# A change to a kernel

A Trainium2 kernel in raw Bass for eight cores. Each change is traced through the code before it is run; then its result is given, and at the end why.

## The inputs

From the reference program:

~~~python
kernel_name = 'mk_seq_preln_d1_jaxref_1024_325dd4'
def setup_inputs(seed: int = 0):
    np.random.seed(seed)
    _w = jnp.asarray
    def _L0_attn_setup():
        import jax, jax.numpy as jnp
        import numpy as np
        DIM = 1024
        HEADS = 16
        GROUPS = 4
        DIM_HEAD = 64
        INNER = HEADS * DIM_HEAD
        KV_DIM = 2 * DIM_HEAD * GROUPS
        B, N = (4, 2048)
        EPS = 1e-06
        def _layernorm(x, scale, bias, eps=EPS):
            mu = jnp.mean(x, axis=-1, keepdims=True)
            var = jnp.mean(jnp.square(x - mu), axis=-1, keepdims=True)
            return (x - mu) * jax.lax.rsqrt(var + eps) * scale + bias
        key = jax.random.key(seed)
        ks = jax.random.split(key, 10)
        lecun = lambda k, shape: jax.random.normal(k, shape, jnp.float32) * (1.0 / np.sqrt(shape[0]))
        return {'x': jax.random.normal(ks[0], (B, N, DIM), jnp.float32), 'ln_scale': jnp.ones((DIM,), jnp.float32), 'ln_bias': jnp.zeros((DIM,), jnp.float32), 'Wq': lecun(ks[1], (DIM, INNER)), 'Wkv': lecun(ks[2], (DIM, KV_DIM)), 'qn_scale': jnp.ones((DIM_HEAD,), jnp.float32), 'qn_bias': jnp.zeros((DIM_HEAD,), jnp.float32), 'kn_scale': jnp.ones((DIM_HEAD,), jnp.float32), 'kn_bias': jnp.zeros((DIM_HEAD,), jnp.float32), 'Wout': lecun(ks[3], (INNER, DIM))}
    _L0_attn_in = _L0_attn_setup()
    def _L0_ffn_setup():
        import jax, jax.numpy as jnp
        import numpy as np
        EMBED_DIM = 1024
        HIDDEN = 4 * EMBED_DIM
        BATCH, SEQ = (4, 4096)
        EPS = 1e-05
        def _quant_weight(w):
            s = jnp.clip(jnp.mean(jnp.abs(w)), EPS, None)
            wq = jnp.clip(jnp.round(w / s), -1.0, 1.0) * s
            return w + jax.lax.stop_gradient(wq - w)
        def _quant_act(x):
            scale = 127.0 / jnp.clip(jnp.max(jnp.abs(x), axis=-1, keepdims=True), EPS, None)
            xq = jnp.clip(jnp.round(x * scale), -128.0, 127.0) / scale
            return x + jax.lax.stop_gradient(xq - x)
        def _bitlinear(x, w):
            return jnp.einsum('bsi,oi->bso', _quant_act(x), _quant_weight(w))
        key = jax.random.key(seed)
        k1, k2, k3 = jax.random.split(key, 3)
        x = jax.random.normal(k1, (BATCH, SEQ, EMBED_DIM), dtype=jnp.float32)
        w1 = jax.random.normal(k2, (HIDDEN, EMBED_DIM), dtype=jnp.float32) * (1.0 / np.sqrt(EMBED_DIM))
        w2 = jax.random.normal(k3, (EMBED_DIM, HIDDEN), dtype=jnp.float32) * (1.0 / np.sqrt(HIDDEN))
        return {'x': x, 'w1': w1, 'w2': w2}
    _L0_ffn_in = _L0_ffn_setup()
    _d = {
        "L0_attn_x": _L0_attn_in["x"],
        "L0_attn_ln_scale": _L0_attn_in["ln_scale"],
        "L0_attn_ln_bias": _L0_attn_in["ln_bias"],
        "L0_attn_Wq": _L0_attn_in["Wq"],
        "L0_attn_Wkv": _L0_attn_in["Wkv"],
        "L0_attn_qn_scale": _L0_attn_in["qn_scale"],
        "L0_attn_qn_bias": _L0_attn_in["qn_bias"],
        "L0_attn_kn_scale": _L0_attn_in["kn_scale"],
        "L0_attn_kn_bias": _L0_attn_in["kn_bias"],
        "L0_attn_Wout": _L0_attn_in["Wout"],
        "L0_ffn_w1": _L0_ffn_in["w1"],
        "L0_ffn_w2": _L0_ffn_in["w2"],
    }
    _x0 = _d["L0_attn_x"]
    _d["L0_attn_x"] = jax.random.normal(jax.random.fold_in(jax.random.key(seed), 1), (16, 2048, 1024), dtype=_x0.dtype)
    del _x0
    return _d
~~~

## The kernel

This version passes the check below. Parts that the changes do not touch are left out, as marked.

~~~python
import numpy as np
import ml_dtypes
from contextlib import ExitStack
import concourse.bass as bass
import concourse.mybir as mybir
from concourse.bass_utils import run_bass_kernel_spmd
from concourse.alu_op_type import AluOpType as OP
F32 = mybir.dt.float32
BF16 = mybir.dt.bfloat16
F16 = mybir.dt.float16
F8 = mybir.dt.float8e4
AF = mybir.ActivationFunctionType
AX = mybir.AxisListType
NSEQ, N, D, NH, NG, DH, HID = 2, 2048, 1024, 16, 4, 64, 4096
NT = NSEQ * N // 128
NB = NSEQ * N // 512
RND = 1536.0
TABLES = "natural_log_exp_and_others"
SLOTS = {"SG": 6, "SH": 4, "LK": 8, "LX": 4, "LAO": 2, "OUT": 4, "SPL": 4}
DMA = ("CONST", "SG", "SH", "LK", "LX", "LAO", "AOS", "OUT", "SPL", "LXT", "WRO", "WRQ", "WQS", "WOS")
TILES = {1: (0, 2), 2: (2, 6), 3: (6, 10), 4: (10, 14), 5: (14, 18), 6: (18, 22), 7: (22, 26), 8: (26, 32)}
STAGE = {2: 3, 3: 7, 4: 11, 5: 15, 6: 19}
FIRST = 36
PE_JOBS = ("XT", "KV", "KT", "Q", "QT", "AT", "WO", "YT", "F1", "HT", "F2", "WS")
def by_act(m, r):
    return r % 2 == 1 and (m == 1 or r < 10)
def chunk(j):
    return 10 + j if j < 6 else j - 6
class Plan:
    def __init__(self):
        self.order = {e: [] for e in ("pe", "act", "dve", "pool", "sp")}
        self.count = {}
        self.value = {}
        self.bank = {}
        self.due = []
        self.now = 0
    def put(self, engine, kind, *ix):
        name = kind + (str(ix[-1] % SLOTS[kind]) if kind in SLOTS else "")
        self.count[name] = self.count.get(name, 0) + 1
        self.value[(kind, *ix)] = (name, self.count[name] * (16 if kind in DMA else 1))
        self.order[engine].append((kind, *ix))
        if kind in PE_JOBS:
            self.bank[(kind, *ix)] = len(self.bank)
    def at(self, delay, engine, kind, *ix):
        self.due.append((self.now + delay, engine, kind, *ix))
    def flush(self, until=None):
        left = []
        for k, (when, *job) in enumerate(self.due):
            if until is not None and tuple(until) in self.value:
                left = left + self.due[k:]
                break
            if when <= self.now or until is not None:
                self.put(*job)
            else:
                left.append((when, *job))
        self.due = left
    def need(self, *job):
        if job not in self.value:
            self.flush(until=job)
        assert job in self.value, job
def make_plan():
    pl = Plan()
    put, at = pl.put, pl.at
    def lk(b):
        for T in range(4 * b, 4 * b + 4):
            put("sp", "LK", T)
    def bn(b):
        for T in range(4 * b, 4 * b + 4):
            put("dve", "BN", T)
    def x_in(b):
        lk(b)
        bn(b)
    def tick():
        pl.now += 1
        pl.flush()
    def x_norm(b):
        put("act", "RX", b)
        if b < 4:
            put("dve", "NM", b)
        for T in range(4 * b, 4 * b + 4):
            put("act" if b < 4 else "dve", "XN", T)
    def xt(b, j):
        put("pe", "XT", b, j)
        put("act" if b < 4 else "dve", "XTE", b, j)
    def kv(T):
        put("pe", "KV", T)
        put("act", "KVE", T)
        put("pool", "KSQ", T)
        if T % 4:
            put("dve", "KRD", T - 1)
    def k_hat(b):
        if b > 0:
            put("sp", "SPL", b)
        put("dve", "KRD", 4 * b + 3)
        put("act", "RK", b)
        for T in range(4 * b, 4 * b + 4):
            put("pool", "KN", T)
    def kt(b):
        put("pe", "KT", b)
        put("dve", "KTE", b)
    def q(T, h):
        if T >= 2:
            pl.need("QN", T - 2)
        put("pe", "Q", T, h)
        put("dve", "QE", T, h)
        if h == 1:
            put("pool", "QSQ", T)
            at(2, "dve", "QRD", T)
            at(3, "act", "RQ", T)
            at(4, "dve", "QN", T)
    def qt(T):
        pl.need("QN", T)
        put("pe", "QT", T)
        put("dve", "QTE", T)
    def lao(T):
        put("sp", "LAO", T)
    def at_(T):
        put("pe", "AT", T)
        put("dve", "ATE", T)
    def wo(T, h):
        pl.need("LX", T)
        if T and h == 0:
            pl.need("YQ", T - 1)
        put("pe", "WO", T, h)
        put("dve", "WOE", T, h)
        if h == 1:
            put("dve", "BN3", T)
            at(2, "act", "R3", T)
            at(3, "dve", "YQ", T)
    def yt(T):
        pl.need("YQ", T)
        put("pe", "YT", T)
        put("dve", "YTE", T)
    def f1(T, n):
        if T and n == 0:
            pl.need("HQ", T - 1)
        put("pe", "F1", T, n)
        put("dve", "F1E", T, n)
        if n == 7:
            at(1, "act", "GEL", T)
            at(2, "dve", "HQ", T)
    def ht(T, j):
        pl.need("HQ", T)
        put("pe", "HT", T, j)
        put("dve", "HTE", T, j)
    def f2(T, h, k):
        if k == 0:
            put("pe", "F2", T, h)
        else:
            pl.order["pe"].append(("F2+", T, h, k))
        if k == 3:
            put("dve", "F2E", T, h)
            if h == 1:
                put("sp", "OUT", T)
                if T + 4 < NT:
                    at(1, "sp", "LX", T + 4)
    def F1(T):
        return [(2.0, f1, T, n) for n in range(8)]
    def F2(T):
        return [(2.0, f2, T, h, k) for h in (0, 1) for k in range(4)]
    def HT(T):
        return [(0.6, ht, T, j) for j in range(4)]
    def Q(T):
        return [(2.0, q, T, h) for h in (0, 1)]
    def WO(T):
        return [(2.0, wo, T, h) for h in (0, 1)]
    def sg_user(i):
        if i < 2:
            return ("dve", "WKC", i)
        if i < 6:
            return ("pool", "WQC", i - 2)
        if i < 10:
            return ("act", "WOC", i - 6)
        if i < 42:
            m, r = 1 - (i - 10) // 16, (i - 10) % 16
            return ("act", "WA", m, r) if by_act(m, r) else ("dve", "WD", m, r)
        return ("dve", "WT", 0, i - 42)
    def weights(i):
        if i < 58:
            job = sg_user(i)
            if job[1] == "WQC":
                put("dve", "WQM", job[2])
            put(*job)
            if job[1] == "WQC" and job[2] == 3:
                put("sp", "WQS", 0)
            if job[1] == "WOC" and job[2] == 3:
                put("sp", "WOS", 0)
            if i in (25, 41):
                put("pe", "WS", job[2])
                put("dve", "WSE", job[2])
        else:
            put("dve", "WT", 1, i - 58)
        if 6 <= i < 37 or 43 <= i < 53:
            put("sp", "SG", i + 5)
        if 55 <= i < 71:
            put("sp", "SH", i - 55)
    put("pool", "ONES", 0)
    x_in(0)
    put("sp", "CONST", 0)
    x_norm(0)
    put("dve", "BND", 0)
    put("act", "BNA", 0)
# ... lines 203 to 221 left out
    for T in range(4):
# ... lines 223 to 232 left out
    for j in range(4):
        xt(2, j)
    weights(3)
    x_norm(3)
    k_hat(1)
    weights(4)
    weights(5)
    kv(8)
    kv(9)
    kt(1)
    kv(10)
    kv(11)
    put("sp", "SG", 8)
    put("sp", "SG", 9)
    put("sp", "SG", 10)
    xt(3, 0)
    q(0, 0)
    xt(3, 1)
    q(0, 1)
    tick()
    xt(3, 2)
    q(1, 0)
    tick()
    xt(3, 3)
    k_hat(2)
    tick()
    q(1, 1)
    tick()
    kv(12)
    qt(0)
    kv(13)
    tick()
    kt(2)
    q(2, 0)
    kv(14)
    tick()
    q(2, 1)
    kv(15)
    tick()
    qt(1)
    k_hat(3)
    tick()
    q(3, 0)
    tick()
    q(3, 1)
    tick()
    qt(2)
    kt(3)
    lk(4)
    tick()
    tick()
    tick()
    qt(3)
    bn(4)
    stream = 6
    for p in range(NB + 1):
        jobs = []
        if p == 0:
            for b in range(4, 8):
                jobs += [(0.0, x_norm, b)]
                if b < 7:
                    jobs += [(0.0, x_in, b + 1)]
                jobs += [(0.6, xt, b, 0), (0.6, xt, b, 1)]
                if b > 4:
                    jobs += [(0.0, k_hat, b - 1)]
                jobs += [(0.6, xt, b, 2), (0.6, xt, b, 3)]
                if b > 4:
                    jobs += [(0.6, kt, b - 1)]
                jobs += [(2.0, kv, T) for T in range(4 * b, 4 * b + 4)]
            jobs += [(0.0, k_hat, 7)]
        A = 4 * (p + 1)
        if p < 2:
            jobs += [(0.0, put, "sp", "LXT", p + 1)]
            jobs += Q(A) + [(0.6, kt, 7)] * (p == 0) + Q(A + 1) + [(0.6, qt, A)] + Q(A + 2) + [(0.6, qt, A + 1)] + Q(A + 3)
            jobs += [(0.6, qt, A + 2), (0.6, qt, A + 3)]
            if p == 1:
                jobs += [(0.0, put, "sp", "WRO", 1), (0.0, lao, 0), (0.0, lao, 1)]
                jobs += [(0.0, put, "sp", "LX", t) for t in range(4)]
                jobs += [(0.0, None)]
        if p:
            for T in range(*TILES[p]):
                if T == 0:
                    jobs += [(0.6, at_, 0)] + WO(0)
                jobs += [(0.6, yt, T)]
                if T + 1 < NT:
                    jobs += [(0.6, at_, T + 1)] + WO(T + 1)
                stage = STAGE.get(p) == T
                if stage:
                    jobs += [(0.0, put, "sp", "WRQ", p), (0.0, put, "sp", "LXT", p + 1)]
                jobs += F1(T)
                if stage:
                    jobs += HT(T - 1) + Q(A) + Q(A + 1) + Q(A + 2) + [(0.6, qt, A)] + Q(A + 3)
                    jobs += [(0.0, put, "sp", "WRO", p), (0.6, qt, A + 1), (0.6, qt, A + 2)] + F2(T - 1)[:4] + [(0.6, qt, A + 3)]
                    jobs += [(0.0, lao, T + 2)] + F2(T - 1)[4:]
                else:
                    if T + 2 < NT:
                        jobs += [(0.0, lao, T + 2)]
                    if T:
                        jobs += HT(T - 1) + F2(T - 1)
            if p == NB:
                jobs += HT(NT - 1) + F2(NT - 1)
        total = sum(j[0] for j in jobs)
        pos, spent, granted = 0, 0.0, 0.0
        bonus = 5.0
        base = (total - (TILES[p][1] - TILES[p][0]) * bonus if 0 < p < NB else total) / 64
        hold = [k for k, j in enumerate(jobs) if j[1] is None]
        if hold:
            early = sum(j[0] for j in jobs[:hold[0]])
            base, then = early / (FIRST - 4), (total - early - bonus) / (64 - FIRST)
        for k in range(64):
            pl.now += 1
            gelu = any(d[2] == "GEL" and d[0] <= pl.now for d in pl.due)
            pl.flush()
            if hold and k == FIRST:
                jobs.pop(hold[0])
                base, granted = then, spent
            while stream < min(74, 6 + (68 * (64 * p + k)) // (64 + FIRST)):
                weights(stream)
                stream += 1
            granted += base + (bonus if gelu and 0 < p < NB else 0.0)
            mid = spent if 1 < p < NB and k == 0 else (spent + granted) / 2
            last = k == 63
            if p < NB:
                i = 128 * p + 2 * k
                for kt2 in (i, i + 1):
                    put("pe", "S", kt2)
                    put("act", "EXP", kt2)
            while pos < len(jobs) and jobs[pos][1] and spent + jobs[pos][0] / 2 < mid:
                cost, fn, *args = jobs[pos]
                fn(*args)
                spent += cost
                pos += 1
            if p < NB or (p == NB and k == 0):
                for kt2 in (128 * p + 2 * k - 2, 128 * p + 2 * k - 1):
                    if kt2 >= 0:
# ... lines 368 to 370 left out
                        if kt2 % 128 == 127:
                            put("sp", "AOS", kt2 // 128)
            while pos < len(jobs) and jobs[pos][1] and (last or spent + jobs[pos][0] / 2 < granted):
                cost, fn, *args = jobs[pos]
                fn(*args)
                spent += cost
                pos += 1
        assert pos == len(jobs)
# ... lines 379 to 382 left out
    def __init__(self, q, plan, sems):
        self.q, self.plan, self.sems, self.passed = q, plan, sems, {}
    def wait_ge(self, *job):
        name, value = self.plan.value[job]
        if self.passed.get(name, 0) < value:
            self.q.wait_ge(self.sems[name], value)
            self.passed[name] = value
def build_program(detect_races=True):
# ... lines 391 to 394 left out
    x_in = nc.dram_tensor("x", [NSEQ * N, D], F32, kind="ExternalInput").ap()
    wq_in = nc.dram_tensor("wq", [D, D], F32, kind="ExternalInput").ap()
    wkv_in = nc.dram_tensor("wkv", [D, 512], F32, kind="ExternalInput").ap()
    wout_in = nc.dram_tensor("wout", [D, D], F32, kind="ExternalInput").ap()
    w1t_in = nc.dram_tensor("w1t", [D, HID], F32, kind="ExternalInput").ap()
    w2t_in = nc.dram_tensor("w2t", [HID, D], F32, kind="ExternalInput").ap()
    ln2_in = nc.dram_tensor("ln2", [128, 16], F32, kind="ExternalInput").ap()
    qkn_in = nc.dram_tensor("qkn", [128, 4], F32, kind="ExternalInput").ap()
    qkr_in = nc.dram_tensor("qkr", [128, 256], F32, kind="ExternalInput").ap()
    idb_in = nc.dram_tensor("idb", [128, 128], BF16, kind="ExternalInput").ap()
    idh_in = nc.dram_tensor("idh", [128, 128], F16, kind="ExternalInput").ap()
    ones_in = nc.dram_tensor("ones", [128, 128], F32, kind="ExternalInput").ap()
    y_out = nc.dram_tensor("y", [NSEQ * N, D], F32, kind="ExternalOutput").ap()
    scr_x = nc.dram_tensor("scr_x", [NB, 128, 4096], BF16).ap()
    scr_ao = nc.dram_tensor("scr_ao", [NB, 128, 4096], BF16).ap()
    scr_wq = nc.dram_tensor("scr_wq", [128, 8192], BF16).ap()
    scr_wo = nc.dram_tensor("scr_wo", [128, 8192], BF16).ap()
    def sb(name, width, dt):
        return es.enter_context(nc.sbuf_tensor(name, [128, width], dt))[:]
    W1f = sb("W1", 8 * HID, F8)
    W1 = W1f.rearrange("p (c w) -> p c w", w=HID)
    WOB = W1f.bitcast(BF16)[:, 8192:16384]
    W2f = sb("W2", 32 * D, F8)
    W2 = W2f.rearrange("p (c w) -> p c w", w=D)
    WR = sb("WR", 8192, BF16)
    WRc = WR.rearrange("p (c w) -> p c w", w=D)
    K = sb("K", 2 * 2 * N, BF16).rearrange("p (s g n) -> p s g n", s=2, g=2)
    V = sb("V", 2 * 4 * 16 * 65, BF16).rearrange("p (s g k d) -> p s g k d", s=2, g=4, k=16)
    QB = [sb(f"QB{i}", 4096, BF16) for i in range(2)]
    QBc = [a.rearrange("p (c w) -> p c w", w=512) for a in QB]
    WKV = QBc[1]
    Pf = sb("P", 4 * 1024, BF16)
    P = Pf.rearrange("p (k w) -> p k w", w=1024)
    AOf = sb("AO", 4 * 1024, BF16)
    AO = AOf.rearrange("p (t w) -> p t w", w=1024)
    XS = sb("XS", 2 * 1024, F32).rearrange("p (k w) -> p k w", w=1024)
    XSb = XS.rearrange("p k w -> p (k w)").bitcast(BF16)
    AOL = XSb[:, 0:2048].rearrange("p (k w) -> p k w", w=1024)
    AOT = XSb[:, 2048:4096].rearrange("p (k c w) -> p k c w", k=2, c=8)
    XQ = sb("XQ", 1024, F32)
    X2 = sb("X2", 4 * 1024, F32).rearrange("p (k w) -> p k w", w=1024)
    XC = sb("XC", 1024, F32)
    YB = sb("YB", 1024, F32)
    YQ = YB.bitcast(F16)[:, 0:1024]
    YT = YB.bitcast(BF16)[:, 1024:2048].rearrange("p (c w) -> p c w", w=128)
    KR = YB.rearrange("p (k w) -> p k w", w=256)
    KS = XC.rearrange("p (k w) -> p k w", w=256)
    H = sb("H", HID, F32)
    HQ = sb("HQ", HID, F16)
    XN = HQ.bitcast(BF16).rearrange("p (t w) -> p t w", w=1024)
    HT = sb("HT", HID, BF16)
    HTc = HT.rearrange("p (c w) -> p c w", w=128)
    XT = [a.rearrange("p (c w) -> p c w", w=512) for a in (QB[0], HT, Pf, HT, XSb, HT, XSb, HT)]
    SG = [W2f.bitcast(F32)[:, 2048 * k:2048 * k + 2048] for k in range(4)] + \
        [H[:, 2048 * k:2048 * k + 2048] for k in range(2)]
    SH = [SG[4], SG[5], HQ.bitcast(F32), HT.bitcast(F32)]
    XK = [X2[:, k] for k in range(4)] + [W1f.bitcast(F32)[:, 1024 * k:1024 * k + 1024] for k in range(4)]
    QH = sb("QH", 2 * 1024, BF16).rearrange("p (k w) -> p k w", w=1024)
    KH = XC.bitcast(BF16)[:, 1024:2048].rearrange("p (t w) -> p t w", w=256)
# ... lines 454 to 460 left out
    def col(name, width):
        cols[name] = sb("s_" + name, width, F32)
        return cols[name]
# ... lines 464 to 469 left out
    mvx = col("mvx", 2 * NT)
    rx = col("rx", NT)
    nmx = col("nmx", 16)
# ... lines 473 to 487 left out
    PS = es.enter_context(nc.psum_tensor("PS", [128, 2 * 1024], F32))[:].rearrange("p (k w) -> p k w", w=1024)
    PV = es.enter_context(nc.psum_tensor("PV", [128, 1024], F32))[:]
    PA = es.enter_context(nc.psum_tensor("PA", [128, 1024], F32))[:]
    PVr = PV.rearrange("p (r w) -> p r w", w=512)
    def bank(dt, *job):
        k = pl.bank[job] % 2
        return PA[:, 512 * k:512 * k + 512] if dt == F32 else \
            PA.bitcast(dt)[:, 1024 * k:1024 * k + 1024]
    CONSUMER = {"XT": "XTE", "KV": "KVE", "KT": "KTE", "Q": "QE", "QT": "QTE", "AT": "ATE", "WO": "WOE",
                "YT": "YTE", "F1": "F1E", "HT": "HTE", "F2": "F2E", "WS": "WSE"}
    by_bank = {n: job for job, n in pl.bank.items()}
    sems = {name: es.enter_context(nc.semaphore("m_" + name)) for name in pl.count}
    vseq = es.enter_context(nc.semaphore("vseq"))
    aseq = es.enter_context(nc.semaphore("aseq"))
    blk = es.enter_context(nc.Block())
    def stages(T):
        return max([2] + [p + 1 for p in STAGE if STAGE[p] + 2 <= T])
    @blk.sync
    def _(q):
        sp = Queue(q, pl, sems)
        for kind, *ix in pl.order["sp"]:
# ... lines 509 to 512 left out
            elif kind == "SG":
# ... lines 514 to 521 left out
                elif 16 <= i < 42:
                    m, r = 1 - (i - 16) // 16, (i - 16) % 16
                    sp.wait_ge("WA" if by_act(m, r) else "WD", m, r)
                elif i >= 48:
                    sp.wait_ge("WT", 0, i - 48)
# ... lines 527 to 540 left out
            elif kind == "SH":
# ... lines 542 to 547 left out
                    sp.wait_ge("XT", 7, 3)
                else:
                    sp.wait_ge("SPL", 7)
                    sp.wait_ge("KV", 31)
                q.dma_start(out=SH[r % 4].rearrange("p (c w) -> p c w", w=1024),
                            in_=w2t_in[256 * r:256 * r + 256].rearrange("(c p) w -> p c w", p=128)
                            ).then_inc(sems[f"SH{r % 4}"], 16)
            elif kind == "LK":
                T, = ix
                if T >= 8:
                    sp.wait_ge("XN", T // 4 * 4 - 5)
                q.dma_start(out=XK[T % 8], in_=x_in[128 * T:128 * T + 128]).then_inc(sems[f"LK{T % 8}"], 16)
            elif kind == "LX":
                T, = ix
                if T >= 4:
                    sp.wait_ge("OUT", T - 4)
                else:
                    sp.wait_ge("XN", 31)
                q.dma_start(out=X2[:, T % 4], in_=x_in[128 * T:128 * T + 128]).then_inc(sems[f"LX{T % 4}"], 16)
            elif kind == "AOS":
                p, = ix
                sp.wait_ge("NRM", 8 * p + 7)
                q.dma_start(out=scr_ao[p], in_=AOf).then_inc(sems["AOS"], 16)
            elif kind == "LAO":
                T, = ix
# ... lines 573 to 576 left out
                q.dma_start(out=AOL[:, T % 2], in_=scr_ao[T // 4, :, 1024 * (T % 4):1024 * (T % 4) + 1024]
                            ).then_inc(sems[f"LAO{T % 2}"], 16)
            elif kind == "SPL":
                b, = ix
                sp.wait_ge("XTE", b, 3)
                q.dma_start(out=scr_x[b], in_=(None, HT, Pf, HT, XSb, HT, XSb, HT)[b]).then_inc(sems[f"SPL{b % 4}"], 16)
            elif kind == "LXT":
                b, = ix
                sp.wait_ge("SPL", b)
                if b == 1:
                    sp.wait_ge("KV", 31)
# ... lines 588 to 602 left out
            elif kind == "WRQ":
                p, = ix
                sp.wait_ge("WO", STAGE[p] + 1, 1)
                q.dma_start(out=WR, in_=scr_wq).then_inc(sems["WRQ"], 16)
            elif kind == "OUT":
                T, = ix
                sp.wait_ge("F2E", T, 1)
                q.dma_start(out=y_out[128 * T:128 * T + 128], in_=X2[:, T % 4]).then_inc(sems[f"OUT{T % 4}"], 16)
        for T in range(NT - 4, NT):
            sp.wait_ge("OUT", T)
    @blk.tensor
    def _(q):
        pe = Queue(q, pl, sems)
        def free(kind, *ix):
            n = pl.bank[(kind, *ix)]
            if n >= 2:
                was, *wix = by_bank[n - 2]
                pe.wait_ge(CONSUMER[was], *wix)
        q.wait_ge(sems["CONST"], 96)
        for kind, *ix in pl.order["pe"]:
# ... lines 623 to 653 left out
            elif kind == "XT":
                b, j = ix
                free("XT", b, j)
                pe.wait_ge("XN", 4 * b + 3)
                o = bank(BF16, "XT", b, j)
                for c in (0, 1):
# ... lines 660 to 663 left out
            elif kind == "KV":
                T, = ix
# ... lines 666 to 702 left out
            elif kind == "QT":
                T, = ix
# ... lines 705 to 711 left out
            elif kind == "AT":
                T, = ix
# ... lines 714 to 720 left out
            elif kind == "WO":
# ... lines 722 to 726 left out
                for c in range(8):
                    ins = q.matmul(out=o, lhsT=AOT[:, T % 2, c], rhs=WRc[:, c, 512 * h:512 * h + 512],
                                   start=(c == 0), stop=(c == 7))
                ins.then_inc(sems["WO"], 1)
            elif kind == "YT":
                T, = ix
# ... lines 733 to 739 left out
            elif kind == "F1":
# ... lines 741 to 748 left out
                ins.then_inc(sems["F1"], 1)
            elif kind == "HT":
                T, j = ix
                free("HT", T, j)
                pe.wait_ge("HQ", T)
                o = bank(F16, "HT", T, j)
                for c in range(8):
                    ins = q.transpose(out=o[:, 128 * c:128 * c + 128],
                                      in_=HQ[:, 1024 * j + 128 * c:1024 * j + 128 * c + 128], identity=idh)
                ins.then_inc(sems["HT"], 1)
            elif kind in ("F2", "F2+"):
                T, h, k = (*ix, 0) if kind == "F2" else ix
                if k == 0:
                    free("F2", T, h)
                    pe.wait_ge("HTE", T, 3)
                    pe.wait_ge("WT", 1, 15)
                o = bank(F32, "F2", T, h)
                for c in range(8 * k, 8 * k + 8):
                    ins = q.matmul(out=o, lhsT=HTc[:, c], rhs=W2[:, c, 512 * h:512 * h + 512],
                                   start=(c == 0), stop=(c == 31))
                if k == 3:
                    ins.then_inc(sems["F2"], 1)
            elif kind == "WS":
                m, = ix
                free("WS", m)
                pe.wait_ge("WA", m, 15 if m else 9)
                pe.wait_ge("WD", m, 14 if m else 15)
                o = bank(F32, "WS", m)
                q.matmul(out=o[:, 0:16], lhsT=ones, rhs=wsum[:, 16 * m:16 * m + 16],
                         start=True, stop=True).then_inc(sems["WS"], 1)
    @blk.scalar
    def _(q):
        act = Queue(q, pl, sems)
        seq = [0]
        def then(ins):
            ins.then_inc(aseq, 1)
            seq[0] += 1
            q.wait_ge(aseq, seq[0])
        q.preload_act_table_set(TABLES)
        act.wait_ge("ONES", 0)
        for kind, *ix in pl.order["act"]:
            if kind == "EXP":
# ... lines 791 to 794 left out
                act.wait_ge("BNE", 0)
                act.wait_ge("SPL", 2)
                act.wait_ge("KV", 11)
                q.activation(out=P[:, i % 4], in_=PS[:, i % 2], func=AF.Exp, bias=nbnd[:, 0:1],
                             scale=0.125).then_inc(sems["EXP"], 1)
            elif kind == "GEL":
                T, = ix
                q.preload_act_table_set("gelu_and_others")
                act.wait_ge("F1E", T, 7)
                q.activation(out=H, in_=H, func=AF.Gelu).then_inc(sems["GEL"], 1)
                q.preload_act_table_set(TABLES)
            elif kind == "BNA":
                act.wait_ge("BND", 0)
                q.preload_act_table_set("sqrt_and_others")
                q.activation(out=gsum[:, 6:8], in_=gsum[:, 1:3], func=AF.Sqrt).then_inc(sems["BNA"], 1)
                q.preload_act_table_set(TABLES)
            elif kind == "RX":
                b, = ix
                act.wait_ge("BN", 4 * b + 3)
                v = mvx[:, 8 * b:8 * b + 8].rearrange("p (t k) -> p t k", k=2)[:, :, 1]
                o = rx[:, 4 * b:4 * b + 4]
                then(q.activation(out=o, in_=v, func=AF.Ln, bias=cst[:, 0:1], scale=float(1.0 + 1e-6)))
                q.activation(out=o, in_=o, func=AF.Exp, scale=-0.5).then_inc(sems["RX"], 1)
            elif kind == "XN":
                T, = ix
                b, t = divmod(T, 4)
                act.wait_ge("NM", b)
                if b:
                    act.wait_ge("XT", b - 1, 3)
                q.activation(out=XN[:, t], in_=XK[T % 8], func=AF.Identity, bias=nmx[:, T:T + 1],
                             scale=rx[:, T:T + 1]).then_inc(sems["XN"], 1)
            elif kind == "XTE":
                b, j = ix
                act.wait_ge("XT", b, j)
                if j == 0 and b == 3:
                    act.wait_ge("SPL", 1)
                    act.wait_ge("KV", 7)
                o = bank(BF16, "XT", b, j)
                xn = XT[b]
                for k in (0, 1):
                    c = 2 * j + k
                    ins = q.activation(out=xn[:, c], in_=o[:, 512 * k:512 * k + 512], func=AF.Identity,
                                       bias=ln2[:, 8 + c:9 + c], scale=ln2[:, c:c + 1])
                ins.then_inc(sems["XTE"], 1)
            elif kind == "KVE":
                T, = ix
# ... lines 841 to 846 left out
                q.activation(out=V[:, s, :, kt, 0:64], in_=o[:, 256:512].rearrange("p (g d) -> p g d", d=64),
                             func=AF.Copy)
                q.activation(out=KR[:, T % 4], in_=o[:, 0:256], func=AF.Copy).then_inc(sems["KVE"], 1)
            elif kind == "RK":
                b, = ix
                act.wait_ge("KRD", 4 * b + 3)
                o = rk[:, 16 * (b % 2):16 * (b % 2) + 16]
                then(q.activation(out=o, in_=ssk[:, 16 * (b % 2):16 * (b % 2) + 16], func=AF.Ln,
                                  bias=cst[:, 1:2], scale=1.0 / 64))
                q.activation(out=o, in_=o, func=AF.Exp, scale=-0.5).then_inc(sems["RK"], 1)
            elif kind == "RQ":
                T, = ix
                act.wait_ge("QRD", T)
                o = rq[:, 16 * (T % 2):16 * (T % 2) + 16]
                then(q.activation(out=o, in_=ssq[:, 16 * (T % 2):16 * (T % 2) + 16], func=AF.Ln,
                                  bias=cst[:, 1:2], scale=1.0 / 64))
                q.activation(out=o, in_=o, func=AF.Exp, scale=-0.5).then_inc(sems["RQ"], 1)
            elif kind == "R3":
                T, = ix
                act.wait_ge("BN3", T)
                o = r3[:, T:T + 1]
                then(q.activation(out=o, in_=mv3[:, 2 * T + 1:2 * T + 2], func=AF.Ln, bias=cst[:, 2:3]))
                q.activation(out=o, in_=o, func=AF.Exp, scale=-0.5).then_inc(sems["R3"], 1)
            elif kind == "WOC":
                i, = ix
                act.wait_ge("SG", 6 + i)
                q.activation(out=WOB[:, 2048 * i:2048 * i + 2048], in_=SG[i],
                             func=AF.Copy).then_inc(sems["WOC"], 1)
            elif kind == "WA":
                m, r = ix
# ... lines 877 to 879 left out
                q.activation(out=w, in_=w, func=AF.Abs,
                             accum_out=wsum[:, 16 * m + r:16 * m + r + 1]).then_inc(sems["WA"], 1)
    @blk.gpsimd
    def _(q):
        pool = Queue(q, pl, sems)
        for kind, *ix in pl.order["pool"]:
# ... lines 886 to 897 left out
            elif kind == "KSQ":
                T, = ix
                pool.wait_ge("KVE", T)
                if T >= 2:
                    pool.wait_ge("KRD", T - 2)
                q.tensor_tensor(out=KS[:, T % 2], in0=KR[:, T % 4], in1=KR[:, T % 4],
                                op=OP.mult).then_inc(sems["KSQ"], 1)
            elif kind == "KN":
                T, = ix
# ... lines 907 to 916 left out
            elif kind == "QSQ":
                T, = ix
# ... lines 919 to 924 left out
    def _(q):
        dve = Queue(q, pl, sems)
        seq = [0]
        def then(ins):
            ins.then_inc(vseq, 1)
            seq[0] += 1
            q.wait_ge(vseq, seq[0])
        for kind, *ix in pl.order["dve"]:
# ... lines 933 to 967 left out
                                            op0=OP.mult, op1=OP.add))
                q.tensor_scalar(out=nbnd, in0=gsum[:, 0:1], scalar1=-0.125 * 1.02, scalar2=-0.5,
                                op0=OP.mult, op1=OP.add).then_inc(sems["BNE"], 1)
            elif kind == "BN":
                T, = ix
                dve.wait_ge("LK", T)
                if T >= 2:
                    dve.wait_ge("BN", T - 2)
                st = bst[:, T % 2]
                q.bn_stats(out=st[:, 0:6], in_=XK[T % 8][:, 0:512])
                then(q.bn_stats(out=st[:, 6:12], in_=XK[T % 8][:, 512:1024]))
                q.bn_aggr(out=mvx[:, 2 * T:2 * T + 2], in_=st).then_inc(sems["BN"], 1)
            elif kind == "NM":
                b, = ix
                dve.wait_ge("RX", b)
                m = mvx[:, 8 * b:8 * b + 8].rearrange("p (t k) -> p t k", k=2)[:, :, 0]
                q.scalar_tensor_tensor(out=nmx[:, 4 * b:4 * b + 4], in0=m, scalar=-1.0, in1=rx[:, 4 * b:4 * b + 4],
                                       op0=OP.mult, op1=OP.mult).then_inc(sems["NM"], 1)
            elif kind == "XN":
                T, = ix
                b, t = divmod(T, 4)
                dve.wait_ge("RX", b)
                dve.wait_ge("BN", T)
                if b:
                    dve.wait_ge("XT", b - 1, 3)
                q.tensor_scalar(out=XN[:, t], in0=XK[T % 8], scalar1=mvx[:, 2 * T:2 * T + 1],
                                scalar2=rx[:, T:T + 1], op0=OP.subtract, op1=OP.mult).then_inc(sems["XN"], 1)
            elif kind == "XTE":
                b, j = ix
                dve.wait_ge("XT", b, j)
                if j == 0 and b == 4:
                    dve.wait_ge("QN", 3)
                elif j == 0:
                    dve.wait_ge("SPL", b - 2)
                    dve.wait_ge("KV", 4 * b - 5)
                o = bank(BF16, "XT", b, j)
                xn = XT[b]
                for k in (0, 1):
                    c = 2 * j + k
                    ins = q.tensor_scalar(out=xn[:, c], in0=o[:, 512 * k:512 * k + 512], scalar1=ln2[:, c:c + 1],
                                          scalar2=ln2[:, 8 + c:9 + c], op0=OP.mult, op1=OP.add)
                ins.then_inc(sems["XTE"], 1)
            elif kind == "KRD":
                T, = ix
                dve.wait_ge("KSQ", T)
                k = T // 4 % 2 * 16 + T % 4 * 4
                q.tensor_reduce(out=ssk[:, k:k + 4], in_=KS[:, T % 2].rearrange("p (g d) -> p g d", d=64),
                                axis=AX.X, op=OP.add).then_inc(sems["KRD"], 1)
            elif kind == "KTE":
                b, = ix
# ... lines 1018 to 1023 left out
            elif kind == "QE":
# ... lines 1025 to 1028 left out
                if T >= 4:
                    dve.wait_ge("SPL", 6)
                    dve.wait_ge("KV", 27)
                if T >= 12:
                    dve.wait_ge("WO", STAGE[T // 4 - 1] + 1, 1)
                q.tensor_copy(out=XS[:, T % 2, 512 * h:512 * h + 512],
                              in_=bank(F32, "Q", T, h)).then_inc(sems["QE"], 1)
            elif kind == "QRD":
                T, = ix
# ... lines 1038 to 1041 left out
            elif kind == "QN":
                T, = ix
# ... lines 1044 to 1050 left out
            elif kind == "QTE":
                T, = ix
# ... lines 1053 to 1060 left out
            elif kind == "ATE":
                T, = ix
                dve.wait_ge("AT", T)
                dve.wait_ge("QN", 4 * stages(T) + 3)
                if T >= 2:
                    dve.wait_ge("WO", T - 2, 1)
                q.tensor_copy(out=AOT[:, T % 2], in_=bank(BF16, "AT", T).rearrange("p (c w) -> p c w", w=128)
                              ).then_inc(sems["ATE"], 1)
            elif kind == "WOE":
                T, h = ix
                dve.wait_ge("WO", T, h)
                dve.wait_ge("LX", T)
                q.tensor_tensor(out=X2[:, T % 4, 512 * h:512 * h + 512], in0=bank(F32, "WO", T, h),
                                in1=X2[:, T % 4, 512 * h:512 * h + 512], op=OP.add).then_inc(sems["WOE"], 1)
            elif kind == "BN3":
                T, = ix
# ... lines 1077 to 1086 left out
            elif kind == "YQ":
                T, = ix
# ... lines 1089 to 1103 left out
            elif kind == "YTE":
                T, = ix
# ... lines 1106 to 1119 left out
            elif kind == "HQ":
                T, = ix
                dve.wait_ge("GEL", T)
                dve.wait_ge("WSE", 1)
                if T >= 1:
                    dve.wait_ge("HQ", T - 1)
                    dve.wait_ge("HT", T - 1, 3)
                else:
                    dve.wait_ge("XT", 7, 3)
# ... lines 1129 to 1136 left out
            elif kind == "HTE":
                T, j = ix
                dve.wait_ge("HT", T, j)
                if T >= 1:
                    dve.wait_ge("F2", T - 1, 1)
                else:
                    dve.wait_ge("SPL", 7)
                q.tensor_scalar(out=HT[:, 1024 * j:1024 * j + 1024], in0=bank(F16, "HT", T, j), scalar1=-RND,
                                scalar2=None, op0=OP.add).then_inc(sems["HTE"], 1)
            elif kind == "F2E":
                T, h = ix
                dve.wait_ge("F2", T, h)
                dve.wait_ge("HQ", T)
                q.scalar_tensor_tensor(out=X2[:, T % 4, 512 * h:512 * h + 512], in0=bank(F32, "F2", T, h),
# ... lines 1151 to 1176 left out
            elif kind == "WSE":
# ... lines 1178 to 1185 left out
                q.tensor_scalar(out=r[:, 4:5], in0=r[:, 1:2], scalar1=-0.5, scalar2=None,
                                op0=OP.mult).then_inc(sems["WSE"], 1)
            elif kind == "WD":
                m, r = ix
                dve.wait_ge("SG", 26 - 16 * m + r)
                dve.wait_ge("ONES", 0)
                q.tensor_reduce(out=wsum[:, 16 * m + r:16 * m + r + 1], in_=SG[(26 - 16 * m + r) % 6], axis=AX.X,
                                op=OP.add, apply_absolute_value=True).then_inc(sems["WD"], 1)
            elif kind == "WT":
                m, r = ix
                dve.wait_ge("WSE", m)
                if m == 0:
                    if r >= 6:
                        dve.wait_ge("SG", 42 + r)
                    dve.wait_ge("WOS", 0)
                    dve.wait_ge("XN", 31)
                    src = SG[r % 6]
                    r = chunk(r)
                else:
                    dve.wait_ge("SH", r)
                    dve.wait_ge("WT", 0, 15)
                    src = SH[r % 4]
                dst = W1[:, r // 2, 2048 * (r % 2):2048 * (r % 2) + 2048] if m == 0 else \
                    W2f[:, 2048 * r:2048 * r + 2048]
                then(q.tensor_scalar(out=dst, in0=src, scalar1=wred[:, 16 * m + 4:16 * m + 5], scalar2=None,
# ... lines 1211 to 1213 left out
    es.close()
    return nc
def head_order():
    out = []
    for c in range(8):
        a = c if c < 4 else c + 4
        out += list(range(64 * a, 64 * a + 64)) + list(range(64 * a + 256, 64 * a + 320))
    return np.array(out)
def make_inmaps(L):
    x = np.ascontiguousarray(np.asarray(L["L0_attn_x"], dtype=np.float32))
# ... lines 1224 to 1226 left out
    shared = dict(
# ... lines 1228 to 1235 left out
        qkn=np.ascontiguousarray(np.stack([np.tile(a, 2) for a in norms], axis=1)),
        qkr=np.ascontiguousarray(np.tile(np.concatenate(norms)[None], (128, 1))),
# ... lines 1238 to 1247 left out
def kernel(**inputs):
    nc = build_program()
    maps = make_inmaps(inputs)
    res = run_bass_kernel_spmd(nc, maps, core_ids=list(range(8)))
    out = np.empty((16, N, D), dtype=np.float32)
    for core in range(8):
        out[2 * core:2 * core + 2] = res.results[core]["y"].reshape(NSEQ, N, D)
    return out
~~~

## The check

Each version is built for the chip and then run in the instruction-level simulator with its race detector on. The run must end, and the outputs must be finite and agree with the reference within bounds. A version can fail by a data race, a semaphore race, a deadlock, NaN or inf, wrong values, a read of memory that it has not written, or a refusal by the build. The simulator fills memory that was never written with NaN and refuses most reads of bytes that still belong to an earlier tile.

## Change 1, to the kernel above

~~~diff
--- before.py
+++ after.py
@@ -18,12 +18,12 @@
 TABLES = "natural_log_exp_and_others"
 SLOTS = {"SG": 6, "SH": 4, "LK": 8, "LX": 4, "LAO": 2, "OUT": 4, "SPL": 4}
 DMA = ("CONST", "SG", "SH", "LK", "LX", "LAO", "AOS", "OUT", "SPL", "LXT", "WRO", "WRQ", "WQS", "WOS")
-TILES = {1: (0, 2), 2: (2, 6), 3: (6, 10), 4: (10, 14), 5: (14, 18), 6: (18, 22), 7: (22, 26), 8: (26, 32)}
-STAGE = {2: 3, 3: 7, 4: 11, 5: 15, 6: 19}
-FIRST = 36
+TILES = {1: (0, 3), 2: (3, 7), 3: (7, 11), 4: (11, 15), 5: (15, 19), 6: (19, 23), 7: (23, 27), 8: (27, 32)}
+STAGE = {2: 4, 3: 8, 4: 12, 5: 16, 6: 20}
+FIRST = 24
 PE_JOBS = ("XT", "KV", "KT", "Q", "QT", "AT", "WO", "YT", "F1", "HT", "F2", "WS")
 def by_act(m, r):
-    return r % 2 == 1 and (m == 1 or r < 10)
+    return r % 4 != 3 if m else r % 2 == 1 and r < 10
 def chunk(j):
     return 10 + j if j < 6 else j - 6
 class Plan:
@@ -77,6 +77,8 @@
         put("act", "RX", b)
         if b < 4:
             put("dve", "NM", b)
+        xn(b)
+    def xn(b):
         for T in range(4 * b, 4 * b + 4):
             put("act" if b < 4 else "dve", "XN", T)
     def xt(b, j):
@@ -92,6 +94,10 @@
         if b > 0:
             put("sp", "SPL", b)
         put("dve", "KRD", 4 * b + 3)
+        k_hat2(b)
+    def gap(cost):
+        return (cost, list)
+    def k_hat2(b):
         put("act", "RK", b)
         for T in range(4 * b, 4 * b + 4):
             put("pool", "KN", T)
@@ -175,6 +181,8 @@
             m, r = 1 - (i - 10) // 16, (i - 10) % 16
             return ("act", "WA", m, r) if by_act(m, r) else ("dve", "WD", m, r)
         return ("dve", "WT", 0, i - 42)
+    def pace(step):
+        return 20 + step if step < 22 else 42 + (step - 22) // 2
     def weights(i):
         if i < 58:
             job = sg_user(i)
@@ -254,52 +262,71 @@
     q(1, 0)
     tick()
     xt(3, 3)
+    weights(6)
+    weights(7)
     k_hat(2)
     tick()
     q(1, 1)
     tick()
     kv(12)
     qt(0)
+    weights(8)
     kv(13)
     tick()
     kt(2)
     q(2, 0)
+    weights(9)
     kv(14)
     tick()
     q(2, 1)
     kv(15)
     tick()
+    weights(10)
+    weights(11)
     qt(1)
     k_hat(3)
     tick()
     q(3, 0)
+    weights(12)
+    weights(13)
     tick()
     q(3, 1)
+    weights(14)
     tick()
     qt(2)
     kt(3)
     lk(4)
+    weights(15)
+    weights(16)
     tick()
+    weights(17)
     tick()
+    weights(18)
     tick()
     qt(3)
     bn(4)
-    stream = 6
+    weights(19)
+    stream = 20
     for p in range(NB + 1):
         jobs = []
         if p == 0:
             for b in range(4, 8):
-                jobs += [(0.0, x_norm, b)]
+                jobs += [(0.0, put, "act", "RX", b)] + [gap(1.5)] + [(0.0, xn, b)]
+                if b > 4:
+                    jobs += [(0.0, put, "dve", "KRD", 4 * b - 1), (0.0, put, "sp", "SPL", b - 1)]
                 if b < 7:
-                    jobs += [(0.0, x_in, b + 1)]
-                jobs += [(0.6, xt, b, 0), (0.6, xt, b, 1)]
+                    jobs += [(0.0, lk, b + 1)]
+                jobs += [gap(2.0), (0.6, xt, b, 0), (0.6, xt, b, 1)]
                 if b > 4:
-                    jobs += [(0.0, k_hat, b - 1)]
+                    jobs += [(0.0, k_hat2, b - 1)]
                 jobs += [(0.6, xt, b, 2), (0.6, xt, b, 3)]
+                if b < 7:
+                    jobs += [(0.0, bn, b + 1)]
+                jobs += [(2.0, kv, 4 * b), (2.0, kv, 4 * b + 1)]
                 if b > 4:
                     jobs += [(0.6, kt, b - 1)]
-                jobs += [(2.0, kv, T) for T in range(4 * b, 4 * b + 4)]
-            jobs += [(0.0, k_hat, 7)]
+                jobs += [(2.0, kv, 4 * b + 2), (2.0, kv, 4 * b + 3)]
+            jobs += [gap(2.0), (0.0, put, "dve", "KRD", 31), (0.0, put, "sp", "SPL", 7), gap(2.0), (0.0, k_hat2, 7)]
         A = 4 * (p + 1)
         if p < 2:
             jobs += [(0.0, put, "sp", "LXT", p + 1)]
@@ -346,7 +373,7 @@
             if hold and k == FIRST:
                 jobs.pop(hold[0])
                 base, granted = then, spent
-            while stream < min(74, 6 + (68 * (64 * p + k)) // (64 + FIRST)):
+            while stream < min(74, pace(64 * p + k)):
                 weights(stream)
                 stream += 1
             granted += base + (bonus if gelu and 0 < p < NB else 0.0)
@@ -554,9 +581,11 @@
                             ).then_inc(sems[f"SH{r % 4}"], 16)
             elif kind == "LK":
                 T, = ix
-                if T >= 8:
+                if T >= 16:
+                    sp.wait_ge("XN", T // 4 * 4 - 1 if T >= 20 else 11)
+                elif T >= 8:
                     sp.wait_ge("XN", T // 4 * 4 - 5)
-                q.dma_start(out=XK[T % 8], in_=x_in[128 * T:128 * T + 128]).then_inc(sems[f"LK{T % 8}"], 16)
+                q.dma_start(out=XK[T % (8 if T < 16 else 4)], in_=x_in[128 * T:128 * T + 128]).then_inc(sems[f"LK{T % 8}"], 16)
             elif kind == "LX":
                 T, = ix
                 if T >= 4:
@@ -771,8 +800,8 @@
             elif kind == "WS":
                 m, = ix
                 free("WS", m)
-                pe.wait_ge("WA", m, 15 if m else 9)
-                pe.wait_ge("WD", m, 14 if m else 15)
+                pe.wait_ge("WA", m, 14 if m else 9)
+                pe.wait_ge("WD", m, 15)
                 o = bank(F32, "WS", m)
                 q.matmul(out=o[:, 0:16], lhsT=ones, rhs=wsum[:, 16 * m:16 * m + 16],
                          start=True, stop=True).then_inc(sems["WS"], 1)
@@ -821,7 +850,7 @@
                 act.wait_ge("NM", b)
                 if b:
                     act.wait_ge("XT", b - 1, 3)
-                q.activation(out=XN[:, t], in_=XK[T % 8], func=AF.Identity, bias=nmx[:, T:T + 1],
+                q.activation(out=XN[:, t], in_=XK[T % (8 if T < 16 else 4)], func=AF.Identity, bias=nmx[:, T:T + 1],
                              scale=rx[:, T:T + 1]).then_inc(sems["XN"], 1)
             elif kind == "XTE":
                 b, j = ix
@@ -974,8 +1003,8 @@
                 if T >= 2:
                     dve.wait_ge("BN", T - 2)
                 st = bst[:, T % 2]
-                q.bn_stats(out=st[:, 0:6], in_=XK[T % 8][:, 0:512])
-                then(q.bn_stats(out=st[:, 6:12], in_=XK[T % 8][:, 512:1024]))
+                q.bn_stats(out=st[:, 0:6], in_=XK[T % (8 if T < 16 else 4)][:, 0:512])
+                then(q.bn_stats(out=st[:, 6:12], in_=XK[T % (8 if T < 16 else 4)][:, 512:1024]))
                 q.bn_aggr(out=mvx[:, 2 * T:2 * T + 2], in_=st).then_inc(sems["BN"], 1)
             elif kind == "NM":
                 b, = ix
@@ -990,7 +1019,7 @@
                 dve.wait_ge("BN", T)
                 if b:
                     dve.wait_ge("XT", b - 1, 3)
-                q.tensor_scalar(out=XN[:, t], in0=XK[T % 8], scalar1=mvx[:, 2 * T:2 * T + 1],
+                q.tensor_scalar(out=XN[:, t], in0=XK[T % (8 if T < 16 else 4)], scalar1=mvx[:, 2 * T:2 * T + 1],
                                 scalar2=rx[:, T:T + 1], op0=OP.subtract, op1=OP.mult).then_inc(sems["XN"], 1)
             elif kind == "XTE":
                 b, j = ix
@@ -1198,7 +1227,7 @@
                     if r >= 6:
                         dve.wait_ge("SG", 42 + r)
                     dve.wait_ge("WOS", 0)
-                    dve.wait_ge("XN", 31)
+                    dve.wait_ge("XN", 15)
                     src = SG[r % 6]
                     r = chunk(r)
                 else:
~~~

### Trace

1. Hunks in order.
 - `TILES`, `STAGE`, `FIRST`: the FFN tiles of each pass, the stage tile, and the start step in pass 1.
 - `by_act`: the act/dve split of the WA/WD abs-sums on the `SG` slots.
 - `x_norm`, `k_hat`: split into `xn` and `k_hat2`, with a no-op `gap`.
 - `pace`: the weight stream's rate. Head: `weights(6)` to `weights(19)` move in, and `stream = 20`.
 - Pass-0 job list: new order of RX, XN, KRD, SPL, LK, BN, KT, KV.
 - `LK`, `BN`, `XN`: `XK` index becomes `T % 4` from T=16, with new LK waits.
 - `WS`: waits on the last WA and WD.
 - `WT` with m=0: waits XN 15 instead of XN 31.

2. `by_act` against `WS`. For m=1, act gets every r with r%4 != 3, the last being 14; dve gets 3, 7, 11, 15. For m=0, act gets 1, 3, 5, 7, 9 and dve the rest up to 15. `pe.wait_ge("WA", m, 14 if m else 9)` and `pe.wait_ge("WD", m, 15)` name the last of each. Job 25 is WD 1,15 and job 41 is WD 0,15, so `job[2]` still names m when WS is placed. For m=0, r of 10 and up stays on dve, so the in-place Abs does not touch the six chunks that WT 0,0..5 reuse. Closed.

3. `XK` reuse. T=8..11 use X2 slots 0..3 and T=12..15 use the W1 half, XK[4..7], bytes 0 to 16383. T=16..19 reuse X2 after `XN` 11. T=20 waits XN 19, T=24 waits XN 23 and T=28 waits XN 27, so each load follows the last reader of its slot. BN of the same tiles is finished too, because dve XN waits `BN` T. The semaphore name stays `LK{T % 8}`: T=20 increments LK4, whose earlier user T=12 was consumed long before. `LX` for T<4 waits XN 31, the last reader of X2. Closed.

4. Can `WT` with XN 15 overwrite a live x tile? WT m=0 writes W1 bytes 2048 × chunk. XK[4..7] has its last reader at T=15, and WOB (bytes 16384 to 32767) is covered by `dve.wait_ge("WOS", 0)`. No later tile uses XK[4..7]. Closed.

5. Pass-0 order. The costs are 13.9 for b=4, 14.5 for each of b=5..7, 4.0 for the closing gaps and 19.0 for the Q part, 80.4 in total; base is 80.4/64 = 1.256.
 - XN 28..31 sit at cost 44.4, about step 35. KV 31 comes near step 44. SPL 7 sits at 59.4, step 47.
 - The stream places job i at step 22 + 2(i-41) for i of 41 and up. SH 2 (job 57) comes at step 54 and SH 3 (job 58) at step 56, after XT 7,3, KV 31 and SPL 7. So `sp.wait_ge("SPL", 7)` has its producer ahead on the same queue.
 - WT 1,15 is job 73, at step 86, which is pass 1, k=22. That is before the FFN starts at k=24, so H, HQ and HT are free of SH data by then.
 - KRD 4b-1 precedes `k_hat2(b-1)`, which precedes KV 4b; KSQ 4b+1 needs KRD 4b-1, already placed. `lk(b+1)` follows `xn(b)`, and `bn(b+1)` precedes the next RX.
 - `gap` calls `list()`, which does nothing.
 No cycle is found here.

6. Weights in the head. WOC 0..3 need SG 6..9; SG 8 to 10 are printed in the head. The placement of SG 6 and 7, and the SG waits for i<16, are left out, but the relative order of jobs 6, 7, 8 and so on is kept. SG i+5 in `weights(i)` reuses the slot of user i-1, already placed. Closed as far as printed.

7. `TILES` and `STAGE` against the attention store. LAO T reads `scr_ao[T // 4, ...]`. That row is written by `q.dma_start(out=scr_ao[p], in_=AOf)` in AOS p.
 - AOS p is placed when `kt2 % 128 == 127`, and kt2 lags: step k of pass p handles `128 * p + 2 * k - 2` and `- 1`. For kt2 = 255 this is pass 2, k=0. So AOS 1 enters the SP order only in pass 2.
 - Old pass 1: `TILES[1] = (0, 2)`, so T=0 and 1 place LAO 2 and 3, both of row 0. LAO 4 came from T=2 in pass 2, where `mid = spent if 1 < p < NB and k == 0` keeps jobs behind AOS 1.
 - New pass 1: (0, 3) adds T=2. `STAGE.get(1)` is None, so the else branch runs `jobs += [(0.0, lao, T + 2)]` with T=2, which is LAO 4 of row 1.

8. Does something delay LAO 4 into pass 2? `lao` is a plain `put("sp", "LAO", T)` with no `need` and no `at`. At k=63 `last` is true and the remaining jobs are drained; `assert pos == len(jobs)` requires it. At that k only kt2 252 and 253 are handled. So LAO 4 stands ahead of AOS 1 in `pl.order["sp"]`.

9. What LAO 4 does then. Its waits are left out (lines 573 to 576). The row it reads has only one writer, AOS 1, which is later on the same SP queue. If LAO 4 waits for AOS 1, SP blocks on a semaphore value that only its own later instruction can produce. If it does not wait, it reads a DRAM row not yet written. `Queue.wait_ge` looks values up in the finished plan, so a wait on a later job builds without an assertion. A kernel that overlaps store and reload through DRAM needs the reload ordered behind the store's completion: the Trainium skill's DMA page states that two DMAs through the same engine are not ordered, and that the completion semaphore has to be waited for. The passing code therefore must have ordered this read behind AOS.

10. Does the cycle spread? With SP stuck on LAO 4, AOS 1 never issues, and later LX, OUT, WRQ and LXT loads stay behind it. The same fault recurs: pass 2 has (3, 7), where T=6 places LAO 8 of row 2 while AOS 2 comes in pass 3.

11. Remaining stage relations. Pass 2 has T=4; WRQ and QE wait WO 5,1, and `WO(T+1)` is placed just before. `stages(6)` gives 3, so ATE 6 waits QN 15, placed in that stage. These are consistent.

12. Weighing. The XK, WT, WS and pass-0 changes close. LAO 4 ahead of AOS 1 on one queue holds on every schedule, since it is fixed by the plan. The forecast is a hang of SP at LAO 4; a read of an unwritten scratch row is the alternative only if the left-out lines lack the AOS wait.

Verdict before the run: it deadlocks (chance of passing: 4 in 100).

### Result

The version deadlocked.

~~~text
DeadlockException: Deadlock detected!
simulate(): machine quiescent with 5 timeline(s) still parked — deadlock:
  Core 0: SP waits for an instruction of its own.
  Core 0: SP is stuck at I-261 (EventSemaphore, just before kernel.py:606): m_AOS (Sem165) is 16 and must be >= 32. SP I-269 (DMACopy, kernel.py:599) would add 16, but comes 8 instructions after this wait, on the same engine; 6 more instructions would add to it.
  Core 0: PE is stuck at I-4922 (EventSemaphore, just before kernel.py:747): m_LAO0 (Sem167) is 32 and must be >= 48. SP I-263 (DMACopy, kernel.py:606) would add 16, but comes 2 instructions after I-261, where SP is stuck; 13 more instructions would add to it.
  Core 0: PL is stuck at I-24182 (EventSemaphore, just before kernel.py:951): m_QE (Sem139) is 24 and must be >= 26. DVE I-25422 (TensorCopy, kernel.py:1063) would add 1, but comes 135 instructions after I-25287, where DVE is stuck; 39 more instructions would add to it.
  Core 0: ACT is stuck at I-21385 (EventSemaphore, just before kernel.py:827): m_S (Sem152) is 258 and must be >= 259. PE I-4943 (Matmult, kernel.py:662) would add 1, but comes 21 instructions after I-4922, where PE is stuck; 765 more instructions would add to it.
  Core 0: DVE is stuck at I-25287 (EventSemaphore, just before kernel.py:1096): m_AT (Sem173) is 4 and must be >= 5. PE I-4930 (Matmult, kernel.py:747) would add 1, but comes 8 instructions after I-4922, where PE is stuck; 27 more instructions would add to it.
~~~

## Trying a fix

Steps 7 to 10 found this: SP's wait just before kernel.py:606 is LAO 4's, for m_AOS >= 32, which is AOS 1 at line 599 on the same queue. PE, at m_LAO0 >= 48, is AT 4. LAO 8, 12 and so on to 28 repeat the slip.

~~~diff
--- before.py
+++ after.py
@@ -338,4 +338,6 @@
                 jobs += [(0.0, None)]
         if p:
+            if p > 1:
+                jobs += [(0.0, lao, 4 * p - 4)]
             for T in range(*TILES[p]):
                 if T == 0:
@@ -353,5 +355,5 @@
                     jobs += [(0.0, lao, T + 2)] + F2(T - 1)[4:]
                 else:
-                    if T + 2 < NT:
+                    if T + 2 < NT and (T + 2) // 4 < p:
                         jobs += [(0.0, lao, T + 2)]
                     if T:
@@ -378,5 +380,5 @@
                 stream += 1
             granted += base + (bonus if gelu and 0 < p < NB else 0.0)
-            mid = spent if 1 < p < NB and k == 0 else (spent + granted) / 2
+            mid = spent if p > 1 and k == 0 else (spent + granted) / 2
             last = k == 63
             if p < NB:
~~~

Each LAO 4p-4 becomes the first job of pass p, behind AOS p-1 and ahead of AT 4p-4; the mid line extends this to pass 8, where LAO 28 would otherwise precede AOS 7. Every LAO is still placed once and in order. PE may wait longer at AT, but its producers are all placed earlier. The remaining risk is a fault in the changed XK, weight or FFN schedule that the hang hid; likely left-out waits cover it. Chance of passing: 80 in 100.

The patched version passed the check.

The run confirms that the patched version completes with matching outputs; it was not run on a chip. The patch cures the fault by placing each row's first reload behind its store. It gives up load lead time: only YT 4p-5 stands between the start of pass p's jobs and AT 4p-4. Moving that AT and its WO behind the same pass's first F1 group would leave more work between the two, but it would not cure the deadlock by itself. No run tested the `mid` hunk alone.

## Why change 1 failed

A wait must not stand ahead of its only producer on the same issuing queue. Here the plan fixes that order: `TILES` decides the pass that places a reload, and `kt2 % 128 == 127` decides when the store is placed.

Before the change, `TILES[1]` was `(0, 2)` and passes 1 to 7 each stopped one tile sooner. The first reload of each of rows 1 to 7 therefore came with the first tile of the next pass. There `mid = spent` held it behind the store in passes 2 to 7, and in pass 8 the work of that tile came ahead of it.

A chip would hang too (not run): the Trainium skill's debugging page lists unsatisfiable semaphore waits as a cause of hangs.

The trace in hindsight. The forecast was right. Steps 7 and 8 decided it: LAO 4 in pass 1, AOS 1 in pass 2. The recounted numbers hold: total 80.4, job 73 at step 86, kt2 254 and 255 in pass 2 at k=0. One reason in step 3 is wrong: XN 8 to 11 run on act, not dve, and there the order behind BN comes through `NM`, `RX` and its wait for `BN` 4b+3. Step 9 inferred the AOS wait from left-out lines, and the message shows that wait before the load. Step 6 also rested on left-out lines, and SP reaching LAO 4 shows that the head's weight stream did not block there. Step 10's recurrence for LAO 8 was never reached in the failing run; the code supports it. The patched version reorders it too and runs to the end, so the changes that the trace closed show no second fault in the check.

To carry over. When a tile range per pass is shifted, recount for each prefetch that moves to another pass which DRAM row it reads. Where the store of that row is issued from the same queue, check that it is placed ahead of the prefetch's wait.
